# A change to a kernel

A Trainium2 kernel in Tile. Each change is traced through the code before it is run; then its result is given, and at the end why.

## The inputs

From the reference program:

~~~python
kernel_name = 'mk_seq_preln_d2_jaxref_r4_440ab6'
~~~

The reference program's inputs, by name, type and shape:

~~~text
L0_attn_x: float32 [8, 512, 256]
L0_attn_gamma: float32 [256]
L0_attn_beta: float32 [256]
L0_attn_w_qkv: float32 [768, 256]
L0_ffn_w_gate: float32 [704, 256]
L0_ffn_w_up: float32 [704, 256]
L0_ffn_w_down: float32 [256, 704]
L1_attn_Wq: float32 [256, 256]
L1_attn_bq: float32 [256]
L1_attn_Wk: float32 [256, 256]
L1_attn_bk: float32 [256]
L1_attn_Wv: float32 [256, 256]
L1_attn_bv: float32 [256]
L1_attn_Wo: float32 [256, 256]
L1_attn_bo: float32 [256]
L1_ffn_w_gate: int32 [768, 256]
L1_ffn_w_up: int32 [768, 256]
L1_ffn_w_down: int32 [256, 768]
~~~

## The kernel

This version passes the check below. Parts that the changes do not touch are left out, as marked.

~~~python
from contextlib import ExitStack
import numpy as np
import concourse.bass as bass
import concourse.tile as tile
from concourse import mybir
from concourse.masks import make_identity
from concourse._compat import with_exitstack
F32 = mybir.dt.float32
BF16 = mybir.dt.bfloat16
F32R = mybir.dt.float32r
I32 = mybir.dt.int32
U16 = mybir.dt.uint16
AF = mybir.ActivationFunctionType
ALU = mybir.AluOpType
AX = mybir.AxisListType
P = 128
B, S, D = 8, 512, 256
H, HD = 16, 16
HP = 32
NT = S // P
NE = D // P
NC = 4
NB = 3
NX = 6
KF = 96
QS = (0, 0, 0, 1, 1, 2)
KS = (0, 1, 2, 0, 1, 0)
F1, F2 = 704, 768
WIN = 64
NW = S // WIN
EPS = 1e-5
FAR = 1e30
QSCALE = HD ** -0.5
SIXTH_UP = float(np.nextafter(np.float32(1.0 / 6.0), np.float32(1.0)))
DOWN = 1.0 - 2.0**-24
MAGIC = 2.0**22 * (1.0 + 2.0**-7)
STEP = 1.0 / 127.0
EXACT = 2048.0
ONES = float(np.array([0x3F803F80], np.uint32).view(np.float32)[0])
# ... lines 40 to 62 left out
):
    nc = tc.nc
    ctx.enter_context(nc.allow_non_contiguous_dma(reason="biases as columns"))
    const = ctx.enter_context(tc.tile_pool(name="const", bufs=1))
    qk = tc.alloc_tile_pool(name="qk", bufs=1, side="right")
    wp = tc.alloc_tile_pool(name="weights0", bufs=1, side="right")
    xp = ctx.enter_context(tc.tile_pool(name="resid", bufs=1))
    small = ctx.enter_context(tc.tile_pool(name="small", bufs=4))
    ps2 = ctx.enter_context(tc.tile_pool(name="ps2", bufs=3, space=bass.MemoryType.PSUM))
    ps1 = ctx.enter_context(tc.tile_pool(name="ps1", bufs=2, space=bass.MemoryType.PSUM))
    hbm = ctx.enter_context(tc.tile_pool(name="hbm", bufs=3, space=bass.MemoryType.DRAM))
    def psum2(name):
        return ps2.tile([P, 2, 512], F32, tag="pair", name=name)
    def psum1(name):
        return ps1.tile([P, 512], F32, tag="one", name=name)
    X = []
    for b in range(B):
        X.append(xp.tile([P, NT, D], F32, tag=f"x{b}", name=f"x{b}"))
    def load_x(b):
        nc.sync.dma_start(X[b], x[b].rearrange("(t p) e -> p t e", p=P))
    for t in range(NT):
        nc.sync.dma_start(X[0][:, t, :], x[0, t * P : (t + 1) * P, :])
    qkv_raw = wp.tile([P, NE, 3 * D], F32, tag="raw", name="qkv_raw")
# ... lines 86 to 88 left out
    gcol = const.tile([P, NE], F32, tag="gcol", name="gcol")
    bcol = const.tile([P, NE], F32, tag="bcol", name="bcol")
# ... lines 91 to 94 left out
    ident = const.tile([P, P], F32, tag="ident", name="ident")
    make_identity(nc, ident)
    minus_b = const.tile([P, P], BF16, tag="minusb", name="minus_b")
    nc.vector.tensor_scalar(minus_b, ident, -1.0, None, ALU.mult)
    mhalf = const.tile([P, NT], F32, tag="mhalf", name="mhalf")
    nc.gpsimd.memset(mhalf, -0.5)
    def keep(t, pattern, base, mult):
        nc.gpsimd.affine_select(
            out=t, in_=t, compare_op=ALU.is_ge, fill=FAR, base=base,
            pattern=pattern, channel_multiplier=mult,
        )
    def only(t, base, sign):
        shape = list(t.shape)
        nc.gpsimd.affine_select(
            out=t, in_=t, compare_op=ALU.is_ge, fill=0.0, base=base,
            pattern=[[0, n] for n in shape[1:-1]] + [[sign, shape[-1]]],
            channel_multiplier=-sign,
        )
    turn = [0]
    def evacuate(dst, src):
        turn[0] += 1
        if turn[0] % 2:
            nc.scalar.copy(dst, src)
        else:
            nc.vector.tensor_copy(dst, src)
    def row_stats(src, tag, twice=False, pinned=False):
        st = small.tile([P, NT, 6], F32, tag="st", name=f"st_{tag}")
        mv = small.tile([P, NT, 2], F32, tag="mv", name=f"mv_{tag}")
# ... lines 123 to 127 left out
        ve = small.tile([P, NT], F32, tag="ve", name=f"ve_{tag}")
        nc.vector.tensor_scalar(ve, mv[:, :, 1], EPS, None, ALU.add)
        rs = small.tile([P, NT], F32, tag="rs", name=f"rs_{tag}")
# ... lines 131 to 133 left out
        mr = small.tile([P, NT], F32, tag="mr", name=f"mr_{tag}")
        nc.vector.scalar_tensor_tensor(mr, mv[:, :, 0], -1.0, rs, ALU.mult, ALU.mult)
        return rs, mr
    def normalize(dst, src, stats, ts=range(NT)):
        rs, mr = stats
        for t in ts:
            nc.scalar.activation(
                dst[:, t, :], src[:, t, :], AF.Identity,
                bias=mr[:, t : t + 1], scale=rs[:, t : t + 1],
            )
    def transposed(dst, src, tag, cs=range(NE), cols=None, pinned=False):
        for c in cs:
            pt = psum1(f"pt_{tag}_{c}")
            for t in range(NT):
                ins = nc.tensor.transpose(
                    pt[:, t * P : (t + 1) * P], src[:, t, c * P : (c + 1) * P], ident
                )
                if pinned:
                    tc.keep_in_program_order(ins)
            if cols is None:
                evacuate(dst[:, c, :], pt)
            else:
                nc.scalar.activation(
                    dst[:, c, :], pt, AF.Identity, bias=cols[1][:, c : c + 1],
                    scale=cols[0][:, c : c + 1],
                )
    def quantize(pool, dst, src, rows, nb, tag, exact):
        full = [rows, nb, 16]
        def wide(t):
            return t.unsqueeze(2).to_broadcast(full)
        def tmp(what, dt=F32):
            t = pool.tile([P, 1024], dt, tag=what, name=f"{what}_{tag}")
            return t[:rows, : nb * 16]
        def blocks(t):
            return t.rearrange("p (n k) -> p n k", k=16)
        def stat(what):
            t = pool.tile([P, 64], F32, tag=what, name=f"{what}_{tag}")
            return t[:rows, :nb]
# ... lines 172 to 213 left out
        if exact:
# ... lines 215 to 222 left out
            nc.vector.tensor_tensor(mg, mg, xn, ALU.subtract)
        else:
            nc.scalar.activation(mg, xn, AF.Abs, scale=MAGIC)
            yield
            nc.vector.scalar_tensor_tensor(xn, mg, MAGIC, xn, ALU.max, ALU.subtract)
            yield
            nc.vector.scalar_tensor_tensor(xn, mg, MAGIC, xn, ALU.max, ALU.subtract)
        nc.gpsimd.tensor_tensor(dst, blocks(mg) if exact else dst, wide(sc), ALU.mult)
        yield
    PAIRS = ((0, 0), (0, 1), (1, 0))
    def split(pool, hi, lo, src, name):
        n = src.free_size()
        full = pool.tile([P, 512], F32, tag="full", name=f"full_{name}", bufs=1)[:, :n]
        nc.scalar.copy(hi, src)
        nc.scalar.copy(full, src)
        nc.gpsimd.tensor_tensor(lo, full, hi.bitcast(F32), ALU.subtract)
    slow = []
    tail = [[]]
    own = const.tile([P, 8], F32, tag="own", name="own")
    nc.gpsimd.memset(own, 0.0)
# ... lines 243 to 247 left out
    VP = []
    def padded_values(pool, n, engine):
        v = pool.tile([P, NT, H, HP], F32, tag=f"vp{n}", name=f"vp{n}", bufs=1)
        engine.memset(v, 0.0)
        nc.gpsimd.memset(v[:, :, :, HD : HD + 1], 1.0)
        VP[n:] = [v]
    padded_values(const, 0, nc.vector)
    wmask = const.tile([P, P], BF16, tag="wmask", name="wmask")
# ... lines 256 to 259 left out
    wmask0 = const.tile([P, P], BF16, tag="wmask0", name="wmask0")
    nc.gpsimd.tensor_copy(wmask0, wmask)
    keep(wmask0, [[1, P]], -WIN, 0)
    def upper(t):
        return t.bitcast(BF16).rearrange("p t a (h two) -> p t a h two", two=2)[:, :, :, :, 1]
    def pin(ins):
        tc.keep_in_program_order(ins)
    def units_tiles(pool, n, what):
        q = pool.tile([P, 8, S], BF16, tag=f"qq{n}", name=f"qq{n}_{what}", bufs=1)
        k = pool.tile([P, 8, S], BF16, tag=f"kk{n}", name=f"kk{n}_{what}", bufs=1)
        nc.vector.tensor_copy(
            k[KF:].bitcast(F32), own[KF:].unsqueeze(2).to_broadcast([32, 8, S // 2])
        )
        return q, k
    QK = [units_tiles(qk, n, "both") for n in range(2)]
    def attention(home, banded, stats, norm, spin, wq_s, wk_s, wv_s, qcol, kcol, bv_bc, post, filler):
        QQ, KK = [q for q, _ in QK], [k for _, k in QK]
        xT = {}
        def values(b, t2):
            vp = VP[b % 2]
            pv = psum1(f"pv_{b}_{t2}")
            for t in (t2, t2 + 1):
                for e in range(NE):
                    pin(nc.tensor.matmul(
                        pv[:, (t - t2) * D : (t - t2 + 1) * D],
                        lhsT=xT[b][:, e, t * P : (t + 1) * P], rhs=wv_s[:, e, :],
                        start=(e == 0), stop=(e == NE - 1),
                    ))
            for t in (t2, t2 + 1):
                src = pv[:, (t - t2) * D : (t - t2 + 1) * D].rearrange("p (h d) -> p h d", d=HD)
                if bv_bc is None:
                    nc.scalar.copy(vp[:, t, :, 0:HD], src)
                else:
                    nc.vector.tensor_tensor(
                        vp[:, t, :, 0:HD], src,
                        bv_bc.rearrange("p (h d) -> p h d", d=HD), ALU.add,
                    )
        VQ = []
        def shifted(b):
            nc.sync.dma_start(VQ[b % 2][:WIN], VP[b % 2][:WIN])
            nc.sync.dma_start(VQ[b % 2][WIN:, 1:], VP[b % 2][WIN:, : NT - 1])
        def pieces(b, m, w, col, name):
# ... lines 302 to 307 left out
            if home[2]:
                t = home[0].tile(
                    [P, 3, S], BF16, tag=f"{name}p", name=f"{name}p_{b}_{m}", bufs=home[2]
                )
            else:
                t = home[3](f"{name}p_{b}_{m}")
            r = home[0].tile(
                [P, S], F32, tag="rem" if home[2] else "full", name=f"{name}r_{b}_{m}",
                bufs=home[2] or 1,
            )
            if col is None:
                nc.scalar.copy(t[:, 0], pp)
                nc.vector.tensor_tensor(r, pp, t[:, 0], ALU.subtract)
            else:
                nc.scalar.activation(t[:, 0], pp, AF.Identity, bias=col[:, m : m + 1])
                nc.vector.scalar_tensor_tensor(
# ... lines 324 to 326 left out
        IN_HBM = {}
        def store(t, r, name):
            ins = nc.gpsimd.tensor_copy(t[:, 1], r)
            if banded:
                pin(ins)
            nc.gpsimd.tensor_tensor(t[:, 2], r, t[:, 1], ALU.subtract)
            far = hbm.tile([3, HD, 8, S], BF16, tag=name[0], name=f"{name}_hbm{int(banded)}")
            for a in range(3):
                nc.sync.dma_start(far[a].rearrange("d h n -> h d n"), t[:, a])
            return far
        def fetch(dst, slots, far):
            s = 0
            while s < 6:
                e = s + 1
                while e < 6 and slots[e] == slots[e - 1] + 1:
                    e += 1
                nc.sync.dma_start(
                    dst[HD * s : HD * e],
                    far[slots[s] : slots[s] + e - s].rearrange("a d h n -> (a d) h n"),
                )
                s = e
        HALF = {}
        def load_q(u):
            HALF[u, 0] = pieces(*u, wq_s, qcol, "q")
        def load_k(u):
            HALF[u, 1] = pieces(*u, wk_s, kcol, "k")
        def stores(u, i):
            IN_HBM[u, i] = store(*HALF.pop((u, i)), f"{'qk'[i]}{u[0]}_{u[1]}")
        def land(u):
            n = (2 * u[0] + u[1]) % NB
            fetch(QQ[n], QS, IN_HBM.pop((u, 0)))
            fetch(KK[n], KS, IN_HBM.pop((u, 1)))
        def turned(b, c):
            if c == 0:
                xT[b] = home[0].tile(
                    [P, NE, S], F32, tag="yT1", name=f"yT{int(banded)}_{b}", bufs=home[1]
                )
            spin(b, c, xT[b])
        units = [(b, m) for b in range(B) for m in range(2)]
        quads = [(b, m, g) for b, m in units for g in range(2)]
        MX = {}
        def scores(i):
            b, m, g = quads[i]
            n = (2 * b + m) % NB
            q, k = QQ[n], KK[n]
            hs = [4 * g + j for j in range(4)]
            MX[i] = small.tile([P, NT, 3, 4], F32, tag="mx", name=f"mx_{b}_{m}_{g}")
            mx = MX[i][:, :, 0, :]
            def causal(t, js):
                w = (t + 1) * P
                per = 512 // w
                sc = psum2(f"s_{b}_{m}_{g}_{js[0]}_{t}")
                for i0 in range(0, len(js), per):
                    part = js[i0 : i0 + per]
                    bank = sc[:, i0 // per, : len(part) * w]
                    for a, j in enumerate(part):
                        pin(nc.tensor.matmul(
                            bank[:, a * w : (a + 1) * w],
                            lhsT=q[:KF, hs[j], t * P : w], rhs=k[:KF, hs[j], :w],
                            start=(a == 0), stop=False, skip_group_check=True,
                        ))
                    pin(nc.tensor.matmul(
                        bank.rearrange("p (i k) -> p i k", k=w)[:, :, t * P :],
                        lhsT=minus_b, rhs=cmask[:, : len(part), :],
                        start=False, stop=True, skip_group_check=True,
                    ))
                dst = mx[:, t, js[0] : js[0] + len(js)]
                if len(js) <= per:
                    src = sc[:, 0, : len(js) * w].rearrange("p (i k) -> p i k", k=w)
                else:
                    src = sc[:, :, : per * w].rearrange("p a (i k) -> p a i k", k=w)
                    dst = dst.rearrange("p (a i) -> p a i", i=per)
                nc.vector.tensor_reduce(dst, src, AX.X, ALU.max)
            def band(t2):
                sc = psum2(f"s_{b}_{m}_{g}_{t2}")
                for t in (t2, t2 + 1):
                    bank = sc[:, t - t2, :].rearrange("p (j k) -> p j k", k=P)
                    two = ((0, WIN), (WIN, P))
                    for p0, p1 in two:
                        mask = wmask0 if t == p0 == 0 else wmask
                        pin(nc.tensor.matmul(
                            bank[p0:p1], lhsT=minus_b[:, p0:p1],
                            rhs=mask.unsqueeze(1).to_broadcast([P, 4, P]), start=True, stop=False,
                            skip_group_check=True,
                        ))
                    for j in range(4):
                        for p0, p1 in two:
                            q0 = t * P + p0
                            lo = max(0, q0 - WIN)
                            pin(nc.tensor.matmul(
                                bank[p0:p1, j, lo + WIN - q0 :],
                                lhsT=q[:KF, hs[j], q0 : q0 + WIN], rhs=k[:KF, hs[j], lo : q0 + WIN],
                                start=False, stop=(j == 3), skip_group_check=True,
                            ))
                nc.vector.tensor_reduce(
                    mx[:, t2 : t2 + 2, :], sc.rearrange("p t (j k) -> p t j k", k=P), AX.X, ALU.max
                )
            if banded:
                return [lambda t2=t2: band(t2) for t2 in range(0, NT, 2)]
            return [
                lambda t=t, js=list(range(j, j + size)): causal(t, js)
                for t, size in ((3, 2), (2, 2), (1, 4), (0, 4)) for j in range(0, 4, size)
            ]
        def maxima(i):
            mx = MX[i]
            for a in range(2):
                nc.vector.tensor_tensor(
                    mx[:, :, a + 1, :], mx[:, :, a, :], upper(mx)[:, :, a, :], ALU.subtract
                )
        def max_rows(i):
            b, m, g = quads[i]
            pc = upper(MX.pop(i))
            q = QQ[(2 * b + m) % NB]
            pm = psum1(f"pm_{b}_{m}_{g}")
            for t in range(NT):
                pin(nc.tensor.matmul(
                    pm[KF : KF + 12, t * P : (t + 1) * P],
                    lhsT=pc[:, t].rearrange("p a h -> p (a h)"), rhs=minus_b,
                    start=True, stop=True,
                ))
            rows = q[KF : KF + 12, 4 * g : 4 * g + 4]
            if banded:
                nc.scalar.copy(rows[:, 0], pm[KF : KF + 12])
                nc.vector.tensor_copy(rows[:, 1:], rows[:, 0:1].to_broadcast([12, 3, S]))
            else:
                nc.scalar.copy(rows[:, 0:2], pm[KF : KF + 12].unsqueeze(1).to_broadcast([12, 2, S]))
                nc.vector.tensor_copy(rows[:, 2:4], rows[:, 0:2])
        class Outputs:
            def __init__(self, i):
                b, m, g = self.at = quads[i]
                self.n = (2 * b + m) % NB
                self.c = 2 * m + g
                self.hs = [4 * g + j for j in range(4)]
                self.ex = {}
                self.o = None
            def tiles(self):
                if banded:
                    return [lambda j=j: self.band([j, j + 1]) for j in (0, 2)]
                return [
                    lambda t=t, js=list(range(j, j + size)): self.causal(t, js)
                    for t, size in ((0, 2), (1, 2), (2, 4), (3, 4)) for j in range(0, 4, size)
                ]
            def causal(self, t, js):
                b, m, g = self.at
                q, k = QQ[self.n], KK[self.n]
                w = S - t * P
                per = 512 // w
                sc = psum2(f"t_{b}_{self.c}_{js[0]}_{t}")
                for i0 in range(0, len(js), per):
                    part = js[i0 : i0 + per]
                    bank = sc[:, i0 // per, : len(part) * w]
                    for a, j in enumerate(part):
                        pin(nc.tensor.matmul(
                            bank[:, a * w : (a + 1) * w],
                            lhsT=k[: KF + 12, self.hs[j], t * P : (t + 1) * P],
                            rhs=q[: KF + 12, self.hs[j], t * P : S],
                            start=(a == 0), stop=(a == len(part) - 1), skip_group_check=True,
                        ))
                ex = home[0].tile(
                    [P, 2, 512], F32, tag="ex", name=f"ex_{b}_{self.c}_{js[0]}_{t}", bufs=NX
                )
                banks = (len(js) + per - 1) // per
                used = min(per, len(js)) * w
                nc.scalar.activation(
                    ex[:, :banks, :used], sc[:, :banks, :used], AF.Exp, scale=QSCALE
                )
                if per * w == 512:
                    diag = ex.rearrange("p a (i k) -> p (a i) k", k=w)[:, : len(js), :P]
                else:
                    diag = ex[:, :banks, :P]
                only(diag, 0, 1)
                for a, j in enumerate(js):
                    self.ex[t, j] = ex[:, a // per, (a % per) * w : (a % per + 1) * w]
            def band(self, js):
                b, m, g = self.at
                q, k = QQ[self.n], KK[self.n]
                sc = psum2(f"t_{b}_{self.c}_{js[0]}")
                for a, j in enumerate(js):
                    h = self.hs[j]
                    pin(nc.tensor.matmul(
                        sc[WIN:, a, :WIN], lhsT=k[: KF + 12, h, :WIN], rhs=q[: KF + 12, h, :WIN],
                        start=True, stop=True, skip_group_check=True,
                    ))
                    for n in range(NW):
                        k0, p0 = n * WIN, n % 2 * WIN
                        hi = min(S, k0 + 2 * WIN)
                        pin(nc.tensor.matmul(
                            sc[p0 : p0 + WIN, a, k0:hi], lhsT=k[: KF + 12, h, k0 : k0 + WIN],
                            rhs=q[: KF + 12, h, k0:hi], start=True, stop=True,
                            skip_group_check=True,
                        ))
                ex = home[0].tile(
                    [P, 2, S], F32, tag="ex", name=f"ex_{b}_{self.c}_{js[0]}", bufs=NX
                )
                nc.scalar.activation(ex, sc, AF.Exp, scale=QSCALE)
                by = ex.rearrange("p a (n two x) -> p (a n) two x", two=2, x=WIN)
                only(by[:WIN, :, 0, :], 0, 1)
                only(by[WIN:, :, 1, :], 0, 1)
                only(by[:WIN, :, 1, :], -1, -1)
                only(by[WIN:, :, 0, :], -1, -1)
                nc.gpsimd.memset(ex[WIN:, :, :WIN], 0.0)
                for a, j in enumerate(js):
                    self.ex[j] = ex[:, a, :]
            def sums(self, ts):
                b, m, g = self.at
                c = self.c
                vp = VP[b % 2]
                if self.o is None:
                    self.o = psum1(f"po_{b}_{c}")
                for t in ts:
                    for j in range(4):
                        pin(nc.tensor.matmul(
                            self.o[HP * j : HP * (j + 1), t * P :],
                            lhsT=vp[:, t, 4 * c + j, :], rhs=self.ex[t, j],
                            start=(t == 0), stop=(t == NT - 1),
                        ))
            def banded_sums(self):
                b, m, g = self.at
                self.o = psum1(f"po_{b}_{self.c}")
                for n in range(NW):
                    for j in range(4):
                        pin(nc.tensor.matmul(
                            self.o[HP * j : HP * (j + 1), n * WIN : (n + 1) * WIN],
                            lhsT=(VP if n % 2 else VQ)[b % 2][:, n // 2, 4 * self.c + j, :],
                            rhs=self.ex[j][:, n * WIN : (n + 1) * WIN], start=True, stop=True,
                        ))
            def copy(self):
                b, m, g = self.at
                self.oT = home[0].tile([P, S], F32, tag="oT", name=f"oT_{b}_{self.c}", bufs=2)
                nc.scalar.copy(self.oT, self.o)
            def finish(self):
                b, m, g = self.at
                c = self.c
                pt = psum1(f"pot_{b}_{c}")
                for t in range(NT):
                    pin(nc.tensor.transpose(
                        pt[:, t * P : (t + 1) * P], self.oT[:, t * P : (t + 1) * P], ident
                    ))
                ptv = pt.rearrange("p (t j d) -> p t j d", t=NT, j=4)
                rz = small.tile([P, NT, 4], F32, tag="rz", name=f"rz_{b}_{c}")
                nc.vector.reciprocal(rz, ptv[:, :, :, HD])
                post(b, c, ptv[:, :, :, 0:HD], rz.unsqueeze(3).to_broadcast([P, NT, 4, HD]))
        count = [0]
        def step():
            count[0] += 1
            if filler is not None and count[0] % 10 in (0, 3, 6):
                next(filler, None)
        def opening():
            norm(0)
            yield
            for c in range(NE):
                turned(0, c)
                yield
            for u in units[:2]:
# ... lines 581 to 587 left out
                if u[1] == 0:
                    values(0, 0)
                    values(0, 2)
                    yield
            if banded:
                for s in scores(0):
                    s()
# ... lines 595 to 598 left out
        def body():
            q, k = units_tiles(home[0], 2, int(banded))
            QQ.append(q)
            KK.append(k)
            padded_values(home[0], 1, nc.gpsimd)
            if banded:
                for n in range(2):
                    v = home[0].tile([P, NT, H, HP], F32, tag=f"vq{n}", name=f"vq{n}", bufs=1)
                    nc.gpsimd.memset(v[WIN:, 0], 0.0)
                    VQ.append(v)
                shifted(0)
            norm(1)
            for i in range(1 if banded else 0, 2):
                for s in scores(i):
                    s()
                maxima(i)
            max_rows(0)
            for c in range(NE):
                turned(1, c)
            load_q(units[2])
            stores(units[2], 0)
            load_k(units[2])
            stores(units[2], 1)
            land(units[2])
            last = None
            for i in range(len(quads) + 1):
                ts, ss, cur = [], [], None
                if i < len(quads):
                    cur = Outputs(i)
                    ts = cur.tiles()
                    if i + 2 < len(quads):
                        ss = scores(i + 2)
                c, r = i // 4, i % 4
                nT = 2 if banded else 6
                side = {p: [] for p in range(nT)}
                def at(p, fn):
                    side[p].append(fn)
                p1, p2, p3 = (0, 1, 0) if banded else (1, 2, 3)
                f1, f2, f3 = (0, 1, 1) if banded else (0, nT - 2, nT - 1)
                if last is not None and not banded:
                    at(p1, lambda: last.sums((2, 3)))
                    at(p1, lambda: last.copy())
                if last is not None:
                    at(p2, lambda: last.finish())
                if r == 0 and c + 1 < B:
                    at(f2 if banded else f1, lambda: values(c + 1, 0))
                if r == (2 if banded else 0) and c + 1 < B:
                    at(f1 if banded else f2, lambda: values(c + 1, 2))
                    if banded:
                        at(f1, lambda: shifted(c + 1))
                if r == 2 and c + 2 < B:
                    at(f1, lambda: turned(c + 2, 0))
                    at(f3, lambda: turned(c + 2, 1))
                if r == 0 and c + 2 < B:
                    at(f3, lambda: stats(c + 2))
                if r == 1 and c + 2 < B:
                    for t in range(NT):
                        at(t % nT, lambda t=t: norm(c + 2, [t]))
                if r % 2 and i // 2 + 3 < len(units):
                    at(f1, lambda: load_q(units[i // 2 + 3]))
                    at(f2, lambda: load_k(units[i // 2 + 3]))
                    at(f3, lambda: stores(units[i // 2 + 3], 0))
                if tail[0]:
                    for p, fn in tail[0].pop(0):
                        at(p, fn)
                if last is not None and banded:
                    at(p1, lambda: last.banded_sums())
                if i + 1 < len(quads):
                    at(p3, lambda: max_rows(i + 1))
                if last is not None and banded:
                    at(p1, lambda: last.copy())
                if cur and not banded:
                    at(f3, lambda: cur.sums((0, 1)))
                if slow:
                    at(f2, slow.pop(0))
                if r % 2 == 0 and i and i // 2 + 2 < len(units):
                    at(p1, lambda: stores(units[i // 2 + 2], 1))
                    at(f2, lambda: land(units[i // 2 + 2]))
                for p in range(max(len(ts), nT if last else 0)):
                    if p < len(ss):
                        ss[p]()
                        step()
                    if p < len(ts):
                        ts[p]()
                        step()
                    for fn in side[p]:
                        fn()
                if ss:
                    maxima(i + 2)
                last = cur
            for group in tail[0]:
                for p, fn in group:
                    fn()
        return opening, body
    wg1 = wp.tile([P, NE, F1], F32, tag="wg1", name="wg1")
    wu1 = wp.tile([P, NE, F1], F32, tag="wu1", name="wu1")
    NH = (F1 + P - 1) // P
    wd1 = wp.tile([P, NH, D], F32, tag="wd1", name="wd1")
    nc.gpsimd.memset(wd1[F1 % P :, NH - 1, :], 0.0)
    def hidden(k):
        return min(P, F1 - k * P)
    def quantized_weights(pool):
        R = 88
        for w, dst, nm in ((w_gate, wg1, "g"), (w_up, wu1, "u")):
            for half in range(2):
                raw = pool.tile([P, 1024], F32, tag="raw", name=f"raw_{nm}{half}", bufs=2)
                rv = raw[:R].rearrange("p (c e) -> p c e", c=4)
                nc.sync.dma_start(
                    rv, w[half * 352 : (half + 1) * 352, :].rearrange("(c p) e -> p c e", p=R)
                )
                blocks = raw[:R].rearrange("p (n k) -> p n k", k=16)
                yield from quantize(pool, blocks, blocks, R, 64, f"w{nm}{half}", True)
                yield
                yield
                for e in range(NE):
                    pt = psum1(f"pw_{nm}_{half}_{e}")
                    for i in range(4):
# ... lines 716 to 718 left out
                        ))
                    nc.scalar.copy(dst[:, e, half * 352 : (half + 1) * 352], pt[:, :352])
                    yield
        for o in range(NE):
            raw = pool.tile([P, 1024], F32, tag="raw", name=f"raw_d{o}", bufs=2)
            nc.sync.dma_start(raw[:, :F1], w_down[o * P : (o + 1) * P, :])
            blocks = raw[:, :F1].rearrange("p (n k) -> p n k", k=16)
            yield from quantize(pool, blocks, blocks, P, F1 // 16, f"wd{o}", True)
            yield
            yield
            for k0, k1 in ((0, 3), (3, NH)):
# ... lines 730 to 735 left out
                for k in range(k0, k1):
                    n = hidden(k)
                    nc.scalar.copy(
                        wd1[:n, k, o * P : (o + 1) * P], pt[:n, (k - k0) * P : (k - k0 + 1) * P]
                    )
                yield
    YT = {}
    def normed(pool, tag, b):
        if tag == "raw":
            y = pool.tile([P, 1024], F32, tag="raw", name=f"fy_{b}", bufs=2)
            y = y.rearrange("p (t e) -> p t e", t=NT)
        else:
            y = pool.tile([P, NT, D], F32, tag=tag, name=f"fy_{b}", bufs=1)
        normalize(y, X[b], row_stats(X[b], f"f{b}"))
        return y
    def quantized(pool, y, b, home):
# ... lines 752 to 754 left out
        if b:
            yT = [
                home.tile([P, NE, S], F32R, tag=f"yT{i}", name=f"fyT{i}_{b}") for i in range(2)
            ]
        else:
            yT = wp.tile([P, NE, S], F32, tag="fyT", name="fyT_0")
        for c in range(NE):
# ... lines 762 to 768 left out
            if b:
                split(pool, yT[0][:, c, :], yT[1][:, c, :], pt, f"f{b}_{c}")
            else:
                nc.scalar.copy(yT[:, c, :], pt)
            if c == 0:
                yield
        YT[b] = yT
    def before_ffn(pool):
# ... lines 777 to 782 left out
        high = HALVES["pool"] = tc.alloc_tile_pool(name="halves", bufs=1, side="right")
        for t, nm, homes in (
            (wg1, "wg", (high, high)), (wu1, "wu", (high, high)), (YT[0], "y", (wp, wp)),
        ):
            tags = (f"{nm}h", f"{nm}l") if nm != "y" else ("wg1", "wu1")
            hi, lo = HALVES[nm] = [
                h.tile(list(t.shape), F32R, tag=tag, name=f"{nm}_{tag}") for h, tag in zip(homes, tags)
            ]
            for e in range(NE):
                nc.scalar.copy(hi[:, e], t[:, e])
                nc.gpsimd.tensor_tensor(lo[:, e], t[:, e], hi[:, e].bitcast(F32), ALU.subtract)
                yield
        YT[0] = HALVES["y"]
    HALVES = {}
    wqp = tc.alloc_tile_pool(name="wquant", bufs=1, side="right")
    with tc.tile_pool(name="attn0", bufs=2) as ap:
        cmask = ap.tile([P, 4, P], BF16, tag="cmask", name="cmask", bufs=1)
# ... lines 800 to 802 left out
        Y = {}
        ready0 = {}
        def stats0(b):
            ready0[b] = row_stats(X[b], f"a{b}", twice=True, pinned=True)
        def norm0(b, ts=range(NT)):
            if b not in ready0:
                stats0(b)
            if 0 in ts:
                Y[b] = ap.tile([P, NT, D], F32, tag="y", name=f"y_{b}", bufs=1)
            normalize(Y[b], X[b], ready0[b], ts)
        def spin0(b, c, dst):
            transposed(dst, Y[b], f"a{b}", [c], (gcol, bcol), True)
        def post0(b, c, o, rz):
            tmp = ap.tile([P, NT, 4, HD], F32, tag="on", name=f"on_{b}_{c}")
            nc.vector.tensor_tensor(tmp, o, rz, ALU.mult)
            xs = X[b][:, :, c * 64 : (c + 1) * 64]
            nc.gpsimd.tensor_tensor(xs, xs, tmp.rearrange("p t j d -> p t (j d)"), ALU.add)
# ... lines 820 to 823 left out
        for _ in opening0():
            pass
        body0()
        for _ in fill:
            pass
    late = ctx.enter_context(tc.tile_pool(name="late", bufs=1))
    raw1 = late.tile([P, 3, NE, D], F32, tag="raw1", name="raw1")
    for i, w in enumerate((wq, wk, wv)):
        nc.sync.dma_start(raw1[:, i], w.rearrange("(c p) f -> p c f", p=P))
    wo1 = late.tile([P, NE, D], F32, tag="wo1", name="wo1")
    nc.sync.dma_start(wo1, wo.rearrange("(c p) f -> p c f", p=P))
    bv_bc = const.tile([P, D], F32, tag="bvb", name="bv_bc")
    nc.sync.dma_start(bv_bc, bv.partition_broadcast(P))
    bo_bc = const.tile([P, D], F32, tag="bob", name="bo_bc")
    nc.sync.dma_start(bo_bc, bo.partition_broadcast(P))
    cols = []
    for v, nm in ((bq, "qcol1"), (bk, "kcol1")):
        t = const.tile([P, 2], F32, tag=nm, name=nm)
        nc.sync.dma_start(t, v.rearrange("(m p) -> p m", p=P))
        cols.append(t)
    qcol1, kcol1 = cols
    home1 = [None, 1, 2, None]
    O = {}
    Y = {}
    ready1 = {}
    def stats1(b):
        ready1[b] = row_stats(X[b], f"c{b}", pinned=True)
    def norm1(b, ts=range(NT)):
        if b not in ready1:
            stats1(b)
        if 0 in ts:
            Y[b] = home1[0].tile([P, NT, D], F32, tag="y", name=f"by_{b}", bufs=1)
        normalize(Y[b], X[b], ready1[b], ts)
        def biased(t):
            nc.gpsimd.tensor_tensor(X[b][:, t, :], X[b][:, t, :], bo_bc, ALU.add)
        for t in ts:
            slow.append(lambda t=t: biased(t))
    def spin1(b, c, dst):
        transposed(dst, Y[b], f"c{b}", [c], None, True)
    def post1(b, c, o, rz):
        if c == 0:
            O[b] = home1[0].tile([P, NT, D], F32, tag="O", name=f"O_{b}")
        nc.vector.tensor_tensor(
            O[b][:, :, c * 64 : (c + 1) * 64].rearrange("p t (j d) -> p t j d", d=HD),
            o, rz, ALU.mult,
        )
        if c < NC - 1:
            return
        oT = home1[0].tile([P, NE, S], F32, tag="OT", name=f"OT_{b}", bufs=1)
        def out_rows(t2):
            pp = psum1(f"pp_{b}_{t2}")
            for t in (t2, t2 + 1):
                for e in range(NE):
                    tc.keep_in_program_order(nc.tensor.matmul(
                        pp[:, (t - t2) * D : (t - t2 + 1) * D],
                        lhsT=oT[:, e, t * P : (t + 1) * P], rhs=wo1[:, e, :],
                        start=(e == 0), stop=(e == NE - 1),
                    ))
            xs = X[b][:, t2 : t2 + 2, :].rearrange("p t e -> p (t e)")
            nc.vector.tensor_tensor(xs, xs, pp, ALU.add)
        tail[0].append([])
        tail[0].append([
            (0, lambda: transposed(oT, O[b], f"o{b}", [0], None, True)),
            (1, lambda: transposed(oT, O[b], f"o{b}", [1], None, True)),
        ])
        tail[0].append([])
        tail[0].append([(0, lambda: out_rows(0)), (1, lambda: out_rows(2))])
    opening1, body1 = attention(
        home1, True, stats1, norm1, spin1, raw1[:, 0], raw1[:, 1], raw1[:, 2], qcol1, kcol1, bv_bc,
        post1, None,
    )
    with tc.tile_pool(name="ffn0", bufs=2) as fp:
        both = []
        def in_turn(name):
            if not both:
                t = wp.tile([P, 2, 3, S], BF16, tag="wd1", name=f"{name}_kp")
                both.extend(t[:, i] for i in range(2))
            return both.pop(0)
        home1[:] = fp, 2, 0, in_turn
        W2 = {}
        most = late.tile([P, 4], F32, tag="most", name="most")
        ones = late.tile([P, 1], F32, tag="ones", name="ones")
        nc.gpsimd.memset(ones, 1.0)
        beyond = late.tile([1, 1], I32, tag="beyond", name="beyond")
        def late_weights():
            for w, nm in ((w_gate2_t, "wg2"), (w_up2_t, "wu2"), (w_down2_t, "wd2")):
                a = w.shape[0] // P
                flat = wp.tile([P, 6 * D], I32, tag="wd1", name=f"{nm}_i")
# ... lines 912 to 915 left out
                t = late.tile([P, 6 * D], F32R, tag=nm, name=f"{nm}_r")
# ... lines 917 to 919 left out
                tc.keep_in_program_order(nc.vector.tensor_reduce(
                    most[:, len(W2) - 1 : len(W2)], t.bitcast(F32), AX.X, ALU.max,
                    apply_absolute_value=True,
                ))
                yield
            nc.vector.tensor_reduce(most[:, 3:4], most[:, 0:3], AX.X, ALU.max)
            nc.vector.tensor_scalar(most[:, 3:4], most[:, 3:4], EXACT, None, ALU.is_gt)
            pt = psum1("beyond")
            nc.tensor.matmul(pt[:1, :1], lhsT=most[:, 3:4], rhs=ones, start=True, stop=True)
            nc.scalar.copy(beyond, pt[:1, :1])
            yield
        def prepare(b):
            y = normed(fp, "y", b)
            yield
            yield from quantized(fp, y, b, fp)
        HID = {}
        wd_halves = [
            wp.tile([P, NH, D], F32R, tag="raw", name="wd_high"),
            fp.tile([P, NH, D], F32R, tag="wdl", name="wd_low", bufs=1),
        ]
        nc.scalar.copy(wd_halves[0], wd1)
        nc.gpsimd.tensor_tensor(
            wd_halves[1], wd1, wd_halves[0].bitcast(F32), ALU.subtract
        )
        rows = [fp.tile([P, NH * P], F32, tag=f"h{i}", name=f"h{i}", bufs=1) for i in range(4)]
        for h in rows:
            nc.gpsimd.memset(h[:, F1:], 0.0)
        def gated(b, t, half):
# ... lines 948 to 960 left out
            sg = fp.tile([P, 352], F32, tag="silu", name=f"sl_{b}_{t}_{half}")
            nc.scalar.activation(sg, gu[:, 0, :352], AF.Silu)
            nc.vector.tensor_tensor(HID[b, t][:, f], sg, gu[:, 1, :352], ALU.mult)
        HT = {}
        def turn_rows(b, t):
            h = HID.pop((b, t))
            hT = HT[b, t] = [
                fp.tile([P, NH, P], F32R, tag=f"hT{i}", name=f"hT{i}_{b}_{t}", bufs=1)
# ... lines 969 to 975 left out
            flat = [x.rearrange("p k t -> p (k t)") for x in hT]
            nc.scalar.copy(flat[0], pt[:, : NH * P])
            nc.vector.tensor_tensor(
                flat[1], pt[:, : NH * P], flat[0].bitcast(F32), ALU.subtract
            )
        def down(b, t):
            hT = HT.pop((b, t))
            pd = psum1(f"pd_{b}_{t}")
            for l, r in PAIRS:
                for k in range(NH):
                    nc.tensor.matmul(
                        pd[:, :D], lhsT=hT[l][:, k, :], rhs=wd_halves[r][:, k, :],
                        start=(l == r == k == 0), stop=(l == 1 and k == NH - 1),
                    )
            nc.vector.tensor_tensor(X[b][:, t, :], X[b][:, t, :], pd[:, :D], ALU.add)
        tiles = [(b, t) for b in range(B) for t in range(NT)]
        quant, ahead, lw, opening = {}, iter(()), late_weights(), opening1()
        for n in range(len(tiles) + 3):
            if n >= 3:
                turn_rows(*tiles[n - 3])
            if n < len(tiles):
                b, t = tiles[n]
                if n == 0:
                    ahead = prepare(1)
                    for _ in range(3):
                        next(ahead)
                elif t == NT - 1 and b + 2 < B:
                    ahead = prepare(b + 2)
                gated(b, t, 0)
# ... lines 1005 to 1009 left out
            if n >= 3:
                down(*tiles[n - 3])
            if 1 <= n <= len(tiles):
                for _ in quant.pop(n - 1):
                    pass
                next(ahead, None)
            if n >= 6:
                next(lw, None)
            if n >= len(tiles) - 5:
                next(opening, None)
                next(opening, None)
        for _ in opening:
# ... lines 1022 to 1024 left out
    with tc.tile_pool(name="attn1", bufs=2) as ap:
        home1[:] = ap, 1, 2, None
        body1()
    qk.release()
    NH2 = F2 // P
    with tc.tile_pool(name="ffn1", bufs=2) as fp:
        def halves(hi, lo, src, engine):
            nc.scalar.copy(hi, src)
            engine.tensor_tensor(lo, src, hi.bitcast(F32), ALU.subtract)
        def pair(what, shape, b):
            return [
                fp.tile(shape, F32R, tag=f"{what}{i}", name=f"{what}{i}_{b}") for i in range(2)
            ]
        YT1 = {}
        def inputs(b):
            y = fp.tile([P, NT, D], F32, tag="y", name=f"gy_{b}")
# ... lines 1041 to 1051 left out
        def down(b, hT, t):
            pd = psum1(f"gpd_{b}_{t}")
            for k in range(NH2):
                for r in range(2):
                    nc.tensor.matmul(
                        pd[:, :D], lhsT=hT[r][:, k, t * P : (t + 1) * P],
                        rhs=W2["wd2"][:, k, :], start=(k == r == 0),
                        stop=(k == NH2 - 1 and r == 1),
                    )
            if t % 2 == 0:
                o2[0] = fp.tile([P, 2, D], F32, tag="o", name=f"go_{b}_{t}", bufs=3)
# ... lines 1063 to 1070 left out
        for _ in inputs(0):
            pass
        for b in range(B):
            yT = YT1.pop(b)
            ahead = inputs(b + 1) if b + 1 < B else iter(())
            hT = pair("hT", [P, NH2, S], b)
            for k in range(NH2):
                gu = psum2(f"ggu_{b}_{k}")
                for i, w in enumerate((W2["wg2"], W2["wu2"])):
                    for e in range(NE):
                        for r in range(2):
# ... lines 1082 to 1084 left out
                            )
                if k and downs:
                    down(*downs.pop(0))
                if k in (1, 4, 5):
                    next(ahead, None)
                sg = fp.tile([P, 512], F32, tag="silu", name=f"gsl_{b}_{k}")
                nc.scalar.activation(sg, gu[:, 0, :], AF.Silu, scale=STEP)
                h = fp.tile([P, 512], F32, tag="h", name=f"gh_{b}_{k}", bufs=3)
# ... lines 1093 to 1097 left out
    with tc.If(nc.values_load(beyond[:1, :1], min_val=0, max_val=P) != 0):
        with tc.tile_pool(name="over", bufs=1) as op:
            W3 = {}
            for w, nm in ((w_gate2_t, "wg3"), (w_up2_t, "wu3"), (w_down2_t, "wd3")):
                a = w.shape[0] // P
                flat = op.tile([P, 6 * D], I32, tag=f"{nm}i", name=f"{nm}_i")
# ... lines 1104 to 1106 left out
                t = op.tile([P, 6 * D], F32, tag=nm, name=nm)
                nc.vector.tensor_scalar(t, flat, STEP, None, ALU.mult)
                W3[nm] = t.rearrange("p (c f) -> p c f", c=a)
            for b in range(B):
                y = op.tile([P, NT, D], F32, tag="y", name=f"oy_{b}")
                normalize(y, X[b], row_stats(X[b], f"o{b}"))
                yT = op.tile([P, NE, S], F32, tag="yT", name=f"oyT_{b}")
                transposed(yT, y, f"o{b}")
                hT = op.tile([P, NH2, S], F32, tag="hT", name=f"ohT_{b}")
                for k in range(NH2):
# ... lines 1117 to 1123 left out
                    sg = op.tile([P, 512], F32, tag="silu", name=f"osl_{b}_{k}")
                    nc.scalar.activation(sg, gu[:, 0, :], AF.Silu)
                    nc.vector.tensor_tensor(hT[:, k, :], sg, gu[:, 1, :], ALU.mult)
                for t in range(NT):
# ... lines 1128 to 1133 left out
                    o = op.tile([P, D], F32, tag="o", name=f"oo_{b}_{t}")
                    nc.vector.tensor_tensor(o, X[b][:, t, :], pd[:, :D], ALU.add)
                    nc.sync.dma_start(out[b, t * P : (t + 1) * P, :], o)
_INS = [
    ("L0_attn_x", False), ("L0_attn_gamma", False), ("L0_attn_beta", False),
    ("L0_attn_w_qkv", True), ("L0_ffn_w_gate", False), ("L0_ffn_w_up", False),
    ("L0_ffn_w_down", False), ("L1_attn_Wq", False), ("L1_attn_bq", False),
    ("L1_attn_Wk", False), ("L1_attn_bk", False), ("L1_attn_Wv", False),
    ("L1_attn_bv", False), ("L1_attn_Wo", False), ("L1_attn_bo", False),
    ("L1_ffn_w_gate", True), ("L1_ffn_w_up", True), ("L1_ffn_w_down", True),
]
def kernel(**inputs):
# ... lines 1146 to 1152 left out
    for name, flip in _INS:
        a = _np.asarray(inputs[name])
        a = _np.ascontiguousarray(a.T if flip else a)
        arrays[f"in_{name}_dram"] = a
        args.append(
            nc.dram_tensor(
# ... lines 1159 to 1161 left out
    args.append(
        nc.dram_tensor("out_0_dram", (B, S, D), _mybir.dt.float32, kind="ExternalOutput").ap()
# ... lines 1164 to 1169 left out
~~~

## The check

Each version is built for the chip and then run in the instruction-level simulator with its race detector on. The run must end, and the outputs must be finite and agree with the reference within bounds. A version can fail by a data race, a semaphore race, a deadlock, NaN or inf, wrong values, a read of memory that it has not written, or a refusal by the build. The simulator fills memory that was never written with NaN and refuses most reads of bytes that still belong to an earlier tile. Tile gives a tile its slot at its first write; tiles of one tag take their slots in the order in which the code first writes them, while other ready work may be reordered; a deadlock over slots is found when the kernel is built.

## Change 1, to the kernel above

~~~diff
--- before.py
+++ after.py
@@ -620,8 +620,8 @@
             load_k(units[2])
             stores(units[2], 1)
             land(units[2])
-            last = None
-            for i in range(len(quads) + 1):
+            last = trail = None
+            for i in range(len(quads) + (2 if banded else 1)):
                 ts, ss, cur = [], [], None
                 if i < len(quads):
                     cur = Outputs(i)
@@ -633,13 +633,16 @@
                 side = {p: [] for p in range(nT)}
                 def at(p, fn):
                     side[p].append(fn)
-                p1, p2, p3 = (0, 1, 0) if banded else (1, 2, 3)
+                p1, p2, p3 = (1, 0, 0) if banded else (1, 2, 3)
                 f1, f2, f3 = (0, 1, 1) if banded else (0, nT - 2, nT - 1)
-                if last is not None and not banded:
-                    at(p1, lambda: last.sums((2, 3)))
+                if banded and i + 1 < len(quads):
+                    at(p3, lambda: max_rows(i + 1))
+                if last is not None:
+                    at(p1, lambda: last.banded_sums() if banded else last.sums((2, 3)))
                     at(p1, lambda: last.copy())
-                if last is not None:
-                    at(p2, lambda: last.finish())
+                done = trail if banded else last
+                if done is not None:
+                    at(p2, lambda: done.finish())
                 if r == 0 and c + 1 < B:
                     at(f2 if banded else f1, lambda: values(c + 1, 0))
                 if r == (2 if banded else 0) and c + 1 < B:
@@ -651,9 +654,9 @@
                     at(f3, lambda: turned(c + 2, 1))
                 if r == 0 and c + 2 < B:
                     at(f3, lambda: stats(c + 2))
-                if r == 1 and c + 2 < B:
+                if r == 1 and c + 2 < B and not banded:
                     for t in range(NT):
-                        at(t % nT, lambda t=t: norm(c + 2, [t]))
+                        at(t, lambda t=t: norm(c + 2, [t]))
                 if r % 2 and i // 2 + 3 < len(units):
                     at(f1, lambda: load_q(units[i // 2 + 3]))
                     at(f2, lambda: load_k(units[i // 2 + 3]))
@@ -661,20 +664,19 @@
                 if tail[0]:
                     for p, fn in tail[0].pop(0):
                         at(p, fn)
-                if last is not None and banded:
-                    at(p1, lambda: last.banded_sums())
-                if i + 1 < len(quads):
+                if i + 1 < len(quads) and not banded:
                     at(p3, lambda: max_rows(i + 1))
-                if last is not None and banded:
-                    at(p1, lambda: last.copy())
                 if cur and not banded:
                     at(f3, lambda: cur.sums((0, 1)))
+                if r == 1 and c + 2 < B and banded:
+                    for t in range(NT):
+                        at(t // 2, lambda t=t: norm(c + 2, [t]))
                 if slow:
                     at(f2, slow.pop(0))
                 if r % 2 == 0 and i and i // 2 + 2 < len(units):
                     at(p1, lambda: stores(units[i // 2 + 2], 1))
                     at(f2, lambda: land(units[i // 2 + 2]))
-                for p in range(max(len(ts), nT if last else 0)):
+                for p in range(max(len(ts), nT if last or done else 0)):
                     if p < len(ss):
                         ss[p]()
                         step()
@@ -685,7 +687,7 @@
                         fn()
                 if ss:
                     maxima(i + 2)
-                last = cur
+                last, trail = cur, last
             for group in tail[0]:
                 for p, fn in group:
                     fn()
@@ -881,13 +883,16 @@
                     ))
             xs = X[b][:, t2 : t2 + 2, :].rearrange("p t e -> p (t e)")
             nc.vector.tensor_tensor(xs, xs, pp, ALU.add)
-        tail[0].append([])
-        tail[0].append([
-            (0, lambda: transposed(oT, O[b], f"o{b}", [0], None, True)),
-            (1, lambda: transposed(oT, O[b], f"o{b}", [1], None, True)),
-        ])
-        tail[0].append([])
-        tail[0].append([(0, lambda: out_rows(0)), (1, lambda: out_rows(2))])
+        for group in (
+            [], [],
+            [
+                (0, lambda: transposed(oT, O[b], f"o{b}", [0], None, True)),
+                (0, lambda: transposed(oT, O[b], f"o{b}", [1], None, True)),
+                (1, lambda: out_rows(0)),
+            ],
+            [], [(1, lambda: out_rows(2))],
+        ):
+            tail[0].append(group)
     opening1, body1 = attention(
         home1, True, stats1, norm1, spin1, raw1[:, 0], raw1[:, 1], raw1[:, 2], qcol1, kcol1, bv_bc,
         post1, None,
~~~

### Trace

1. The diff, hunk by hunk.
 - Loop head: `trail` is added, and the banded loop gains one trip (34 instead of 33).
 - Banded positions: `p1, p2` swap to (1, 0). `max_rows` moves to the front of side[0]. `banded_sums` and `copy` move to side[1]. `finish` now acts on `trail`. Touched: tag "one" in PSUM (2 slots), "oT" (2), "ex" (6), `VP`/`VQ`.
 - `norm` in banded mode: positions t//2, appended later. Touches tag "y" (1 slot) and `slow`.
 - Removal of the old banded `banded_sums`, `max_rows` and `copy` appends.
 - The trip count of the inner loop uses `last or done`.
 - `last, trail = cur, last`.
 - `post1`: the groups per batch become five: two empty, one with both transposes plus `out_rows(0)`, one empty, one with `out_rows(2)`. Touches `tail[0]`, tags "OT" (1) and "O" (pool default, `bufs=2`), `X[b]`.

2. Which output does each trip hold? At trip i, `last` is quad i-1 and `trail` is quad i-2. Trip 0 has neither; trip 1 sums quad 0; trip 2 finishes quad 0 and sums quad 1; trip 32 sums quad 31 and finishes 30; trip 33 finishes 31. At trip 33 `last` is None (cur was None at 32), but `done` is set, so the inner loop runs 2 passes. All 32 quads are finished. The lambdas run within their own trip, so `done` and `last` hold the intended values.

3. Slots of "oT" and "ex". In trip i, `finish(i-2)` at p=0 reads its oT, then `copy(i-1)` at p=1 writes the next. Two slots suffice. "ex" holds two tiles for quad i-1 and two for quad i, four of six.

4. Are `VP` bytes overwritten before the delayed sums? At trip 4c, `banded_sums` of quad 4c-1 (batch c-1) sits at side[1], and `values(c + 1, 0)` at f2 = 1 writes the same `VP[(c+1) % 2]`. The sums are appended first, so the read precedes the write in program order. `shifted(c + 1)` comes at trip 4c+2, after the last `VQ` read. That closes it.

5. `max_rows(i+1)` needs `MX[i+1]`, filled by `scores(i+1)` and `maxima(i+1)` in trip i-1 (or before the loop). `stores(.., 1)` is now at side[1] and is still appended before `land` at side[1], so `IN_HBM` is filled before its pop. `land` at even i overwrites the slot of unit i/2-1, last read by `Outputs.band` of quad i-1, in trip i-1. No trouble there.

6. `norm(c + 2, [t])` at t//2 puts t=0,1 in side[0] and t=2,3 in side[1]; t=0 allocates `Y` first. `turned(c + 2, 0)` comes one trip later. The `slow` entries total 32 and are popped one per trip from trip 0; all are gone by trip 31.

7. Now the tail queue. `post1` with c == 3 for batch b runs in `finish` of quad 4b+3, hence in trip 4b+5. It appends five groups there, after that trip's `tail[0].pop(0)`. One group is popped per trip, while a batch arrives every four trips. Does the queue drift?
 - b=0: appended in trip 5; popped 6 [], 7 [], 8 transposes, 9 [], 10 `out_rows(2)`.
 - b=1: appended in trip 9, behind one left-over group; 11 [], 12 [], 13 transposes, 14, 15.
 - b=2: appended in trip 13; 16, 17, 18 transposes, 19, 20.
 - b=3: appended in trip 17; 21, 22, 23 transposes, 24, 25.
 So the transposes of `O[b]` run in trip 5b+8. Before the change there were four groups for four trips, transposes in trip 4b+6, with no drift.

8. "OT" has one slot, but the queue is FIFO: `out_rows(2)` of b runs before the transposes of b+1, so the drift does not harm it.

9. "O" has two slots: `O[b] = home1[0].tile([P, NT, D], F32, tag="O", name=f"O_{b}")`, with no bufs, in `tc.tile_pool(name="attn1", bufs=2)`. `O[b]` is first written by `finish` of quad 4b, in trip 4b+2. `O[b+2]` is therefore first written in trip 4b+10 and needs the slot of `O[b]`, released by the transposes in trip 5b+8.
 - b=0: release in trip 8, write in trip 10. Fits.
 - b=1: release 13, write 14. Fits.
 - b=2: release 18, write 18; but `finish` stands before the tail in side[0].
 - b=3: release 23, write 22. The write comes a whole trip before the reads that free its slot.

10. Can reordering rescue b=2? In trip 18 the PE transposes of `finish(16)` fill one "one" tile, `pot`, whose reader `post1` waits for the slot of `O[2]`. The DVE write is not pinned, so other ready work can go on. The second "one" slot serves `values`, `turned` and then the two transposes of `O[2]`, each evacuated in turn. With that, `O[2]` is released and `O[4]` gets its slot. This place can pass.

11. Can reordering rescue b=3? In trip 22, `finish(20)` writes `pt = psum1(...)`, and its `nc.vector.tensor_tensor` into `O[5]` waits: `O[3]` and `O[4]` hold both slots (`O[4]` is transposed only in trip 28). `pot` of quad 20 therefore keeps one "one" slot. The rest of trip 22 passes through the other slot; `po` of quad 21 is emptied by the copy.
 In trip 23, side[0] holds `max_rows(24)`, `finish(21)`, `load_q`, then the tail with the transposes of `O[3]`. `finish(21)` transposes into a second `pot`, taking the last "one" slot. Its reader `post1` writes another slice of `O[5]`, the same tile without a slot. Both "one" slots are now held by tiles that wait for `O[5]`.

12. Might the transposes of `O[3]` run before `finish(21)`? No: `finish` issues `pin(nc.tensor.transpose(...))`, and the tail calls `transposed(oT, O[b], ..., [0], None, True)`, where `pinned` calls `tc.keep_in_program_order(ins)`. They stay behind on PE, and the "one" tiles are also first written in code order. They need a "one" slot through `psum1(f"pt_{tag}_{c}")`, and the pool `ps1` has `bufs=2`. The cycle is: `O[5]` waits for release of `O[3]`; `O[3]` waits for its transposes; the transposes wait for a "one" slot; both slots wait for writes into `O[5]`.

13. Remaining places: `pieces`, `scores` and `opening` are partly left out, but no line of theirs frees an "O" slot. The operands of the moved calls keep their engines and memories, so no new legality question arises. Dependencies on `X[b]` between `biased` and `out_rows` are tracked by Tile.

14. Weighing: the cycle of steps 11 and 12 does not depend on the schedule, since all of its PE members are pinned and its slots are counted. No wrong order of bytes was found elsewhere. The forecast is that the build finds the slot deadlock, caused by five tail groups per four trips and reached at `O[5]`.

Verdict before the run: it deadlocks (chance of passing: 5 in 100).

### Result

The version deadlocked.

~~~text
DeadlockException: Deadlock detected!
Tile O_5_12372 (needed by I-12373, InstTensorTensor from kernel.py::868) is waiting for a slot of tag 'O' of pool 'attn1' (bufs=2); all of that tag's slots are held by O_3_10906, O_4_11630.
Tile pq_7_0_12559 (needed by I-12560, InstMatmult from kernel.py::304) is waiting for a slot of tag 'one' of pool 'ps1' (bufs=2); all of that tag's slots are held by pot_5_0_12365, pot_5_1_12551.
If the tiles on a line above must be live at the same time, raise bufs= for their tag or give some of them another tag.
  line 1170, in kernel: with _tile.TileContext(nc) as tc:
~~~

## Trying a fix

Steps 7, 9, 11 and 12 found it: `O_5` waits on `O_3` and `O_4`; `pot_5_0` and `pot_5_1` hold both "one" slots. `pq_7_0`, from trip 23's `load_q`, blocks ahead of the transposes freeing `O_3`. The repair must supply four groups per four trips.

~~~diff
--- before.py
+++ after.py
@@ -891,5 +891,5 @@
                 (1, lambda: out_rows(0)),
             ],
-            [], [(1, lambda: out_rows(2))],
+            [(1, lambda: out_rows(2))],
         ):
             tail[0].append(group)
~~~

With four groups, the transposes of `O[b]` run in trip 4b+8 and `out_rows(2)` in 4b+9, without drift. `O[b+2]` is first written in trip 4b+10, so two slots suffice; "OT" is free long before trip 4b+12. The last batch drains after the loop in the same order. No tile is added. The risk is another slot cycle in left-out lines, since `out_rows(2)` now shares a trip with `norm` and the loads. Chance of passing: 88 in 100.

The patched version passed the check.

The patched version passes, so the run confirms that no slot cycle or other fault is left for the check; it was not run on a chip. The patch cures the fault: the fifth group is gone. That the repair "must" supply four groups is too strict: the message also names `bufs=`, and with three slots of tag "O" the five groups would release `O[b]` in trip 5b+8, before the first write of `O[b+3]` in trip 4b+14, for each b up to 4, the last that matters with eight batches. Whether the memory has room for that slot was not tried. It gives up the empty trip between the transposes with `out_rows(0)` and `out_rows(2)`; the rest of the change stays. The printed code shows no other producer for `tail[0]` to mend.

## Why change 1 failed

A queue popped once per trip keeps pace only if it gains no more groups than there are trips between batches, and a slot's readers must not depend on the write that waits for that slot. Both follow from `tail[0].pop(0)` and the two slots of tag "O". Before the change, four groups per batch kept the transposes in trip 4b+6, ahead of the first write of `O[b+2]` in trip 4b+9.

On a chip. The build stops while the instructions are being ordered, so no program exists and nothing reaches a chip.

The trace in hindsight. The forecast was right. Step 7 decided it, with the drift of one trip per batch, and step 9 found the late batch where the write comes before the reads. One remark is false: step 13 counts `scores` among the functions that are partly left out, but `scores` is printed in full; the verdict does not rest on it. For `pieces` and `opening`, which are partly left out, step 13 can only call its claim likely. Step 11 lists `load_q` ahead of the tail; step 12 passes over it and goes to the transposes, which queue behind it. The message's holders settle step 10: `O[4]` did get its slot. The patched version passed with four groups, which bears out the count of step 7.

To carry over. When a change alters how many groups a producer appends to a queue that is popped once per loop trip, compare groups per batch with trips per batch, and count for a late batch whether the readers that free a slot still come before the write that needs it.
